# A change to a kernel

A Trainium2 kernel in raw Bass for eight cores. Each change is traced through the code before it is run; then its result is given, and at the end why.

## The inputs

From the reference program:

~~~python
kernel_name = 'mk_prb_d1_jaxref_1024_3e473a'
def setup_inputs(seed: int = 0):
    np.random.seed(seed)
    _w = jnp.asarray
    def _L0_attn_setup():
        import jax, jax.numpy as jnp
        import numpy as np
        B, N, D = (8, 2048, 1024)
        key = jax.random.key(seed)
        k1, k2, k3, k4 = jax.random.split(key, 4)
        data = jax.random.normal(k1, (B, N, D), dtype=jnp.float32)
        W1 = jax.random.normal(k2, (1, D), dtype=jnp.float32) * 0.02
        b1 = jnp.zeros((D,), dtype=jnp.float32)
        W2 = jax.random.normal(k3, (2 * D, D), dtype=jnp.float32) * 0.02
        return {'data': data, 'W1': W1, 'b1': b1, 'W2': W2}
    _L0_attn_in = _L0_attn_setup()
    def _L0_ffn_setup():
        import jax, jax.numpy as jnp
        import numpy as np
        D_MODEL, D_FF, RANK = (1024, 4096, 256)
        B, S = (4, 4096)
        key = jax.random.key(seed)
        ks = jax.random.split(key, 7)
        return {'x': jax.random.normal(ks[0], (B, S, D_MODEL), dtype=jnp.float32), 'U1': jax.random.normal(ks[1], (D_MODEL, RANK), dtype=jnp.float32) * 0.02, 'V1': jax.random.normal(ks[2], (RANK, D_FF), dtype=jnp.float32) * 0.02, 'b1': jnp.zeros((D_FF,), dtype=jnp.float32), 'U2': jax.random.normal(ks[3], (D_FF, RANK), dtype=jnp.float32) * 0.02, 'V2': jax.random.normal(ks[4], (RANK, D_MODEL), dtype=jnp.float32) * 0.02, 'b2': jnp.zeros((D_MODEL,), dtype=jnp.float32)}
    _L0_ffn_in = _L0_ffn_setup()
    _d = {
        "L0_attn_data": _L0_attn_in["data"],
        "L0_attn_W1": _L0_attn_in["W1"],
        "L0_attn_b1": _L0_attn_in["b1"],
        "L0_attn_W2": _L0_attn_in["W2"],
        "L0_ffn_U1": _L0_ffn_in["U1"],
        "L0_ffn_V1": _L0_ffn_in["V1"],
        "L0_ffn_b1": _L0_ffn_in["b1"],
        "L0_ffn_U2": _L0_ffn_in["U2"],
        "L0_ffn_V2": _L0_ffn_in["V2"],
        "L0_ffn_b2": _L0_ffn_in["b2"],
    }
    _x0 = _d["L0_attn_data"]
    _d["L0_attn_data"] = jax.random.normal(jax.random.fold_in(jax.random.key(seed), 1), (16, 2048, 1024), dtype=_x0.dtype)
    del _x0
    return _d
~~~

## The kernel

This version passes the check below.

~~~python
import numpy as np
import ml_dtypes
import concourse.bass as bass
import concourse.mybir as mybir
from contextlib import ExitStack
from concourse.bass_utils import run_bass_kernel_spmd
from concourse.alu_op_type import AluOpType
F32 = mybir.dt.float32
BF16 = mybir.dt.bfloat16
I32 = mybir.dt.int32
AFT = mybir.ActivationFunctionType
AX = mybir.AxisListType
MUL, ADD, SUB, MAX, MIN = (AluOpType.mult, AluOpType.add, AluOpType.subtract,
                           AluOpType.max, AluOpType.min)
NB = 2
SEQ = 2048
D = 1024
DC = 8
NT = 4
LAG = 3
ZCAP = 30.0
BATCHES = ((0, 2), (2, 4), (4, 8), (8, 12), (12, 16))
def ring_table():
    order = []
    for b in range(NB):
        order += [("sim", b, i, k) for i in range(16) for k in range(i // 4 + 1)]
        order += [("P", b, t, rc) for t in range(NT) for rc in range(2)]
        for t in range(NT):
            order += [("H", b, t, fc) for fc in range(32)]
            order += [("out", b, i, h) for i in range(4 * t, 4 * t + 4) for h in range(2)]
    at, freed, before = {}, [0] * 4, [None] * 4
    for n, key in enumerate(order):
        bank = n % 4
        at[key] = (bank, n // 4 + 1, before[bank])
        if key[0] == "out":
            _, b, i, h = key
            before[bank] = ("out", 2 * (16 * b + i) + h + 1)
        else:
            freed[bank] += 1
            before[bank] = ("s_free", freed[bank])
    return at
def chunk_numbers():
    at, n = {}, 0
    for b in range(NB):
        for i in range(16):
            for k in range(i // 4 + 1):
                at[b, i, k] = n
                n += 1
    return at
def build_program():
    nc = bass.Bass("TRN2", target_bir_lowering=False)
    es = ExitStack()
    x = nc.dram_tensor("x", [NB, SEQ, D], F32, kind="ExternalInput")
    W1 = nc.dram_tensor("W1", [128, 8], F32, kind="ExternalInput")
    b1 = nc.dram_tensor("b1", [128, 8], F32, kind="ExternalInput")
    W2 = nc.dram_tensor("W2", [2 * D, D], F32, kind="ExternalInput")
    U1 = nc.dram_tensor("U1", [D, 256], F32, kind="ExternalInput")
    V1 = nc.dram_tensor("V1", [256, 4096], F32, kind="ExternalInput")
    fb1 = nc.dram_tensor("fb1", [128, 32], F32, kind="ExternalInput")
    U2 = nc.dram_tensor("U2", [4096, 256], F32, kind="ExternalInput")
    V2 = nc.dram_tensor("V2", [256, D], F32, kind="ExternalInput")
    b2 = nc.dram_tensor("b2", [1, D], F32, kind="ExternalInput")
    idb = nc.dram_tensor("idb", [128, 128], BF16, kind="ExternalInput")
    out = nc.dram_tensor("out", [NB, SEQ, D], F32, kind="ExternalOutput")
    def sb(name, shape, dt=F32):
        return es.enter_context(nc.sbuf_tensor(name, shape, dt))
    def ps(name, shape, dt=F32):
        return es.enter_context(nc.psum_tensor(name, shape, dt))
    def sem(name):
        return es.enter_context(nc.semaphore("sem_" + name))
    w2sb = sb("w2sb", [128, 16 * 1024], BF16)
    u1sb = sb("u1sb", [128, 8 * 256], BF16)
    v1sb = sb("v1sb", [128, 2 * 4096], BF16)
    u2sb = sb("u2sb", [128, 32 * 256], BF16)
    v2sb = sb("v2sb", [128, 2 * 1024], BF16)
    xT = [sb(f"xT{i}", [128, 8 * 512], BF16) for i in range(5)]
    stage = sb("stage", [128, 12 * 1024])
    cf = [sb(f"cf{i}", [128, 8 * 512], BF16) for i in range(2)]
    xntok = [sb(f"xntok{i}", [128, 1024], BF16) for i in range(2)]
    hb = sb("hb", [128, 4 * 512], BF16)
    pT = [sb(f"pT{i}", [128, 2 * 512], BF16) for i in range(4)]
    b2b = sb("b2b", [128, 1024])
    bc = sb("bc", [128, 2048])
    identbf = sb("identbf", [128, 128], BF16)
    onesf = sb("onesf", [128, 128])
    w1c = sb("w1c", [128, 8])
    b1c = sb("b1c", [128, 8])
    fb1c = sb("fb1c", [128, 32])
    bnout = sb("bnout", [128, 4 * 12])
    mv = [sb(f"mv{i}", [128, 16 * 2]) for i in range(2)]
    a2 = sb("a2", [128, 32])
    i2 = sb("i2", [128, 32])
    y2 = sb("y2", [128, 32])
    t2 = sb("t2", [128, 32])
    nr = [sb(f"nr{i}", [128, 32]) for i in range(2)]
    biasn = [sb(f"biasn{i}", [128, 16]) for i in range(2)]
    rs3 = [sb(f"rs3{i}", [128, 16 * 3], BF16) for i in range(2)]
    cpart = sb("cpart", [128, 64])
    csum = sb("csum", [128, 16])
    cd = sb("cd", [128, 16])
    c3 = sb("c3", [128, 16 * 3], BF16)
    tiny = sb("tiny", [128, 2])
    hbf = [hb[:, i * 512:(i + 1) * 512] for i in range(4)]
    qT = hb[:, 0:1024]
    crows = hb[:, 1024:2048].bitcast(F32)
    slots = [stage[:, i * 1024:(i + 1) * 1024] for i in range(12)]
    z32 = [stage[:, (6 + 2 * h) * 1024:(8 + 2 * h) * 1024] for h in range(2)]
    zb = stage[:, 10 * 1024:12 * 1024].bitcast(BF16)
    sbank = [ps(f"s{i}", [128, 512]) for i in range(4)]
    qbank = [ps(f"q{i}", [128, 512]) for i in range(2)]
    tbank = [ps(f"tb{i}", [128, 512]) for i in range(2)]
    tbf = [t[:, :].bitcast(BF16) for t in tbank]
    const_in = sem("const_in")
    b2_in = sem("b2_in")
    x_full = [sem(f"x_full{i}") for i in range(12)]
    u1_in = sem("u1_in")
    v1_in = sem("v1_in")
    u2_in = sem("u2_in")
    w2_in = sem("w2_in")
    v2_in = sem("v2_in")
    set_done = sem("set_done")
    bn_done = [sem(f"bn_done{i}") for i in range(2)]
    v_col = sem("v_col")
    pre_sqrt = sem("pre_sqrt")
    sqrt_done = sem("sqrt_done")
    stat_done = [sem(f"stat_done{i}") for i in range(2)]
    r_split = [sem(f"r_split{i}") for i in range(2)]
    rb_full = sem("rb_full")
    rb_copied = sem("rb_copied")
    xn_full = [sem(f"xn_full{i}") for i in range(2)]
    tb_full = [sem(f"tb_full{i}") for i in range(2)]
    tb_free = [sem(f"tb_free{i}") for i in range(2)]
    s_full = [sem(f"s_full{i}") for i in range(4)]
    s_free = [sem(f"s_free{i}") for i in range(4)]
    c_split = sem("c_split")
    strips_full = sem("strips_full")
    strip0_copied = sem("strip0_copied")
    strips_copied = sem("strips_copied")
    cb_full = [sem(f"cb_full{i}") for i in range(2)]
    cb_copied = [sem(f"cb_copied{i}") for i in range(2)]
    z_ready = sem("z_ready")
    exp_done = sem("exp_done")
    ln_done = sem("ln_done")
    cf_done = sem("cf_done")
    q_full = [sem(f"q_full{i}") for i in range(2)]
    qc_done = [sem(f"qc_done{i}") for i in range(2)]
    res_ready = sem("res_ready")
    out_done = sem("out_done")
    st_done = [sem(f"st_done{i}") for i in range(4)]
    R = ring_table()
    CH = chunk_numbers()
    def slot_of(b, g):
        return xT[(4 * b + g) % 5]
    def tb_use(b, i):
        return 9 * b + i // 2 + 1
    def freed_before(e, key):
        _, _, prev = R[key]
        if prev is not None:
            what, value = prev
            e.wait_ge(out_done if what == "out" else s_free[R[key][0]], value)
    def bank_full(e, key):
        bank, n, _ = R[key]
        e.wait_ge(s_full[bank], n)
        return bank
    u1v = U1.rearrange("(c p) r -> p c r", p=128)
    v1v = V1.rearrange("(c p) f -> p c f", p=128)
    u2v = U2.rearrange("(c p) r -> p c r", p=128)
    v2v = V2.rearrange("(c p) d -> p c d", p=128)
    w2v = W2.rearrange("(c p) d -> p c d", p=128)
    b2bc, _ = bass.broadcast_tensor_aps(b2[0:1, :], b2b[:, :])
    def res_slot(n):
        return 2 + n % 4
    def sync_program(e):
        def tile_in(b, i, slot):
            e.dma_start(out=slots[slot], in_=x[b, i * 128:(i + 1) * 128, :]).then_inc(x_full[slot], 16)
        def residual(n):
            if n < 4:
                e.wait_ge(xn_full[0], 16)
            else:
                e.wait_ge(st_done[n % 4], 16 * (n // 4))
            tile_in(n // 16, n % 16, res_slot(n))
        for i in range(16):
            if i >= 12:
                e.wait_ge(xn_full[0], i - 12 + 1)
            tile_in(0, i, i % 12)
        for n in range(4):
            residual(n)
        for g in range(4):
            for j in range(4):
                if g == 0 and j < 2:
                    e.wait_ge(xn_full[0], 16)
                elif j < 2:
                    e.wait_ge(xn_full[1], 4 * g - 2 + j + 1)
                else:
                    e.wait_ge(bn_done[1], 4 * g + j - 2 + 1)
                tile_in(1, 4 * g + j, j % 2)
            for j in range(4):
                if j < 2:
                    e.wait_ge(bn_done[1], 4 * g + j + 2 + 1)
                else:
                    e.wait_ge(xn_full[1], 4 * g + j - 2 + 1)
                tile_in(1, 4 * g + j, j % 2)
            for n in range(4 * g + 4, 4 * g + 8):
                residual(n)
        for n in range(20, 32):
            residual(n)
    def tensor_program(e):
        def transposes(b, i):
            src, bank = xntok[i % 2], i % 2
            e.wait_ge(xn_full[b], i + 1)
            if tb_use(b, i) > 1:
                e.wait_ge(tb_free[bank], tb_use(b, i) - 1)
            for dc in range(DC):
                ins = e.transpose(tbf[bank][:, dc * 128:(dc + 1) * 128],
                                  src[:, dc * 128:(dc + 1) * 128], identbf[:, :])
            ins.then_inc(tb_full[bank], 1)
        def r_rows(b, n, j0, j1):
            e.wait_ge(r_split[b], n + 1)
            if 5 * b + n > 0:
                e.wait_ge(rb_copied, 5 * b + n)
            if b == 1:
                e.wait_ge(qc_done[1], n + 1)
            for j in range(j0, j1):
                for s in range(3):
                    ins = e.matmul(qbank[1][:, (j - j0) * 128:(j - j0 + 1) * 128],
                                   rs3[b][:, 3 * j + s:3 * j + s + 1].to_broadcast([128, 128]),
                                   identbf[:, :], start=(s == 0), stop=(s == 2))
            ins.then_inc(rb_full, 1)
        def column_sum(b, i, k, last):
            bank, _, _ = R["sim", b, i, k]
            e.wait_ge(s_free[bank], sims_freed[b, i, k])
            w = 512 if k < i // 4 else (i % 4) * 128
            e.matmul(qbank[0][32 * k:32 * k + 3, 0:w], rs3[b][:, 3 * i:3 * i + 3],
                     hbf[CH[b, i, k] % 4][:, 0:w], start=(i == 4 * k + 1), stop=last,
                     skip_group_check=True)
        def row_sums(b, g):
            e.wait_ge(c_split, 4 * b + g + 1)
            for jj in range(4):
                ins = e.matmul(qbank[0][32 * g:32 * g + 3, jj * 128:(jj + 1) * 128],
                               c3[:, 3 * (4 * g + jj):3 * (4 * g + jj) + 3], identbf[:, :],
                               start=False, stop=(g == 3 and jj == 3), skip_group_check=True)
            return ins
        def sims(b):
            pend = []
            for i in range(16):
                g = i // 4
                if b == 0:
                    if i == 0:
                        transposes(0, 0)
                        transposes(0, 1)
                        r_rows(0, 0, 0, 2)
                    if i == 2:
                        transposes(0, 2)
                        transposes(0, 3)
                        r_rows(0, 1, 2, 4)
                    if i == 4:
                        transposes(0, 4)
                        transposes(0, 5)
                        r_rows(0, 2, 4, 8)
                        transposes(0, 6)
                        transposes(0, 7)
                    if i == 7:
                        transposes(0, 8)
                        transposes(0, 9)
                    if i == 8:
                        r_rows(0, 3, 8, 12)
                        transposes(0, 10)
                        transposes(0, 11)
                    if i == 10:
                        transposes(0, 12)
                        transposes(0, 13)
                    if i == 11:
                        transposes(0, 14)
                        transposes(0, 15)
                    if i == 12:
                        r_rows(0, 4, 12, 16)
                e.wait_ge(tb_free[i % 2], tb_use(b, i))
                if i % 2 == 0 and i > 0:
                    e.wait_ge(tb_free[1], tb_use(b, i - 1))
                if b == 1 and i == 0:
                    e.wait_ge(qc_done[0], 4)
                own, s_ = slot_of(b, g), i % 4
                for k in range(g + 1):
                    key = ("sim", b, i, k)
                    bank = R[key][0]
                    freed_before(e, key)
                    w = 512 if k < g else (s_ + 1) * 128
                    other = slot_of(b, k)
                    for dc in range(DC):
                        ins = e.matmul(sbank[bank][:, 0:w],
                                       own[:, dc * 512 + s_ * 128:dc * 512 + (s_ + 1) * 128],
                                       other[:, dc * 512:dc * 512 + w],
                                       start=(dc == 0), stop=(dc == DC - 1))
                    ins.then_inc(s_full[bank], 1)
                    if len(pend) == 2:
                        column_sum(b, *pend.pop(0), False)
                    if k < g or s_ > 0:
                        pend.append((i, k))
                if s_ == 1 and g > 0:
                    row_sums(b, g - 1)
            return pend
        def project(b, t, rc):
            key = ("P", b, t, rc)
            bank = R[key][0]
            freed_before(e, key)
            src = slot_of(b, t)
            for dc in range(DC):
                ins = e.matmul(sbank[bank][:, :], u1sb[:, dc * 256 + rc * 128:dc * 256 + (rc + 1) * 128],
                               src[:, dc * 512:(dc + 1) * 512], start=(dc == 0), stop=(dc == DC - 1))
            ins.then_inc(s_full[bank], 1)
        def spread(b, g, ready, value, dst, done):
            e.wait_ge(ready, value)
            e.matmul(dst[:, :], onesf[32 * g:32 * g + 3, :], crows[32 * g:32 * g + 3, :],
                     start=True, stop=True).then_inc(done, 1)
        def hidden(b, t, fc):
            key = ("H", b, t, fc)
            bank = R[key][0]
            freed_before(e, key)
            for rc in range(2):
                ins = e.matmul(sbank[bank][:, :], v1sb[:, rc * 4096 + fc * 128:rc * 4096 + (fc + 1) * 128],
                               pT[t][:, rc * 512:(rc + 1) * 512], start=(rc == 0), stop=(rc == 1))
            ins.then_inc(s_full[bank], 1)
        def q_add(b, t, fc):
            bank = R["H", b, t, fc][0]
            e.wait_ge(s_free[bank], hidden_freed[b, t, fc])
            for rc in range(2):
                ins = e.matmul(qbank[rc][:, :], u2sb[:, fc * 256 + rc * 128:fc * 256 + (rc + 1) * 128],
                               hbf[fc % 4][:, :], start=(fc == 0), stop=(fc == 31))
                if fc == 31:
                    ins.then_inc(q_full[rc], 1)
        def ffn(b, t):
            for rc in range(2):
                bank = R["P", b, t, rc][0]
                e.wait_ge(s_free[bank], project_freed[b, t, rc])
            if b == 0 and t == 0:
                e.wait_ge(v1_in, 64)
            for fc in range(LAG):
                hidden(b, t, fc)
            for fc in range(32):
                if fc + LAG < 32:
                    hidden(b, t, fc + LAG)
                if fc == 0:
                    if t == 0:
                        e.wait_ge(strips_copied, 3 * (b + 1))
                        e.wait_ge(cb_copied[1], b + 1)
                        if b == 0:
                            e.wait_ge(u2_in, 64)
                    else:
                        e.wait_ge(qc_done[0], 4 * b + t)
                        e.wait_ge(qc_done[1], 4 * b + t)
                        if b == 0:
                            e.wait_ge(rb_copied, 5 + t)
                q_add(b, t, fc)
        def out_half(b, t, i, h):
            key = ("out", b, i, h)
            bank = R[key][0]
            freed_before(e, key)
            s_ = i % 4
            src, c = slot_of(b, t), cf[t % 2]
            for dc in range(DC):
                e.matmul(sbank[bank][:, :], src[:, dc * 512 + s_ * 128:dc * 512 + (s_ + 1) * 128],
                         w2sb[:, dc * 1024 + h * 512:dc * 1024 + h * 512 + 512],
                         start=(dc == 0), stop=False)
            e.wait_ge(cf_done, 2 * (4 * b + t) + 2)
            for dc in range(DC):
                e.matmul(sbank[bank][:, :], c[:, dc * 512 + s_ * 128:dc * 512 + (s_ + 1) * 128],
                         w2sb[:, (8 + dc) * 1024 + h * 512:(8 + dc) * 1024 + h * 512 + 512],
                         start=False, stop=False)
            e.wait_ge(qc_done[0], 4 * b + t + 1)
            e.wait_ge(qc_done[1], 4 * b + t + 1)
            for rc in range(2):
                ins = e.matmul(sbank[bank][:, :], qT[:, rc * 512 + s_ * 128:rc * 512 + (s_ + 1) * 128],
                               v2sb[:, rc * 1024 + h * 512:rc * 1024 + h * 512 + 512],
                               start=False, stop=(rc == 1))
            ins.then_inc(s_full[bank], 1)
        e.wait_ge(const_in, 64)
        e.wait_ge(set_done, 1)
        for b in range(NB):
            pend = sims(b)
            if b == 0:
                e.wait_ge(u1_in, 16)
            project(b, 0, 0)
            for i, k in pend:
                column_sum(b, i, k, True)
            project(b, 0, 1)
            row_sums(b, 3).then_inc(strips_full, 1)
            project(b, 1, 0)
            project(b, 1, 1)
            e.wait_ge(rb_copied, 5 if b == 0 else 9)
            spread(b, 0, strip0_copied, b + 1, qbank[1], cb_full[0])
            project(b, 2, 0)
            e.wait_ge(tb_free[0], tb_use(b, 14))
            spread(b, 1, strips_copied, 3 * b + 1, tbank[0], tb_full[0])
            project(b, 2, 1)
            e.wait_ge(tb_free[1], tb_use(b, 15))
            spread(b, 2, strips_copied, 3 * b + 2, tbank[1], tb_full[1])
            project(b, 3, 0)
            e.wait_ge(cb_copied[0], b + 1)
            spread(b, 3, strips_copied, 3 * b + 3, qbank[1], cb_full[1])
            project(b, 3, 1)
            for t in range(NT):
                ffn(b, t)
                if b == 0 and t == 0:
                    e.wait_ge(w2_in, 128)
                    e.wait_ge(v2_in, 16)
                for i in range(4 * t, 4 * t + 4):
                    out_half(b, t, i, 0)
                    if b == 0:
                        transposes(1, i)
                    out_half(b, t, i, 1)
                if b == 0:
                    r_rows(1, t, 4 * t, 4 * t + 4)
    sims_freed, project_freed, hidden_freed = {}, {}, {}
    count = [0] * 4
    for key in sorted((k for k in R if k[0] != "out"), key=lambda k: (R[k][1], R[k][0])):
        bank = R[key][0]
        count[bank] += 1
        {"sim": sims_freed, "P": project_freed, "H": hidden_freed}[key[0]][key[1:]] = count[bank]
    def vector_program(e):
        ncol = 0
        def after(ins):
            nonlocal ncol
            ncol += 1
            ins.then_inc(v_col, 1)
            return ncol
        def settle(ins):
            e.wait_ge(v_col, after(ins))
        def stats(b, i, slot, full):
            e.wait_ge(x_full[slot], full)
            o = bnout[:, 12 * (i % 4):12 * (i % 4) + 12]
            e.bn_stats(o[:, 0:6], slots[slot][:, 0:512])
            settle(e.bn_stats(o[:, 6:12], slots[slot][:, 512:1024]))
            e.bn_aggr(mv[b][:, 2 * i:2 * i + 2], o).then_inc(bn_done[b], 1)
        def column_math(b, n, j0, j1):
            m2 = mv[b][:, :].rearrange("p (i s) -> p i s", s=2)
            mean, var = m2[:, j0:j1, 0], m2[:, j0:j1, 1]
            u, sq = a2[:, j0:j1], a2[:, 16 + j0:16 + j1]
            ru, rs = i2[:, j0:j1], i2[:, 16 + j0:16 + j1]
            both = [v[:, :].rearrange("p (s i) -> p s i", s=2)[:, :, j0:j1] for v in (a2, i2, y2, t2, nr[b])]
            ab, ib, yb_, tb_, nb_ = both
            e.wait_ge(bn_done[b], j1)
            settle(e.tensor_scalar(out=u, in0=var, scalar1=1e-5, scalar2=None, op0=ADD))
            settle(e.reciprocal(ru, u))
            settle(e.tensor_tensor(out=t2[:, j0:j1], in0=var, in1=ru, op=MUL))
            settle(e.tensor_scalar(out=sq, in0=t2[:, j0:j1], scalar1=float(D), scalar2=1e-12, op0=MUL, op1=MAX))
            if b == 0:
                e.reciprocal(rs, sq).then_inc(pre_sqrt, 1)
                e.wait_ge(sqrt_done, n + 1)
                settle(e.tensor_tensor(out=tb_, in0=yb_, in1=yb_, op=MUL))
                settle(e.tensor_tensor(out=tb_, in0=tb_, in1=ab, op=MUL))
                settle(e.tensor_scalar(out=tb_, in0=tb_, scalar1=-0.5, scalar2=1.5, op0=MUL, op1=ADD))
                settle(e.tensor_tensor(out=nb_, in0=yb_, in1=tb_, op=MUL))
            else:
                a_int, y_int = ab.bitcast(I32), yb_.bitcast(I32)
                settle(e.tensor_scalar(out=y_int, in0=a_int, scalar1=1, scalar2=None,
                                       op0=AluOpType.arith_shift_right))
                settle(e.tensor_scalar(out=y_int, in0=y_int, scalar1=-1.0, scalar2=float(0x5f3759df),
                                       op0=MUL, op1=ADD))
                settle(e.tensor_scalar(out=ib, in0=ab, scalar1=-0.5, scalar2=None, op0=MUL))
                for it in range(3):
                    settle(e.tensor_tensor(out=tb_, in0=yb_, in1=yb_, op=MUL))
                    settle(e.tensor_tensor(out=tb_, in0=tb_, in1=ib, op=MUL))
                    settle(e.scalar_tensor_tensor(out=nb_ if it == 2 else yb_, in0=tb_, scalar=1.5, in1=yb_,
                                                  op0=ADD, op1=MUL))
            invs, r = nr[b][:, j0:j1], nr[b][:, 16 + j0:16 + j1]
            e.scalar_tensor_tensor(out=biasn[b][:, j0:j1], in0=mean, scalar=-1.0, in1=invs,
                                   op0=MUL, op1=MUL).then_inc(stat_done[b], 1)
            split3(r, t2[:, j0:j1], rs3[b], j0, j1).then_inc(r_split[b], 1)
        def split3(src, rest, dst, j0, j1):
            d = dst[:, :].rearrange("p (i s) -> p i s", s=3)
            settle(e.tensor_copy(d[:, j0:j1, 0], src))
            settle(e.tensor_tensor(out=rest, in0=src, in1=d[:, j0:j1, 0], op=SUB))
            settle(e.tensor_copy(d[:, j0:j1, 1], rest))
            return e.tensor_tensor(out=d[:, j0:j1, 2], in0=rest, in1=d[:, j0:j1, 1], op=SUB)
        def sim_row(b, i):
            g = i // 4
            for k in range(g + 1):
                bank = bank_full(e, ("sim", b, i, k))
                w = 512 if k < g else (i % 4 + 1) * 128
                if k == g:
                    e.wait_ge(rb_copied, copied_for(b, i))
                e.scalar_tensor_tensor(out=hbf[CH[b, i, k] % 4][:, 0:w], in0=sbank[bank][:, 0:w], scalar=0.0,
                                       in1=bc[:, k * 512:k * 512 + w], op0=MAX, op1=MUL,
                                       accum_out=cpart[:, 4 * i + k:4 * i + k + 1]).then_inc(s_free[bank], 1)
        def copied_for(b, i):
            if b == 1:
                return 9
            return next(n for n, (j0, j1) in enumerate(BATCHES) if i < j1) + 1
        def counter_part(b, g):
            cs = csum[:, 4 * g:4 * g + 4]
            bank = R["sim", b, 4 * g + 3, g][0]
            e.wait_ge(s_free[bank], sims_freed[b, 4 * g + 3, g])
            settle(e.tensor_reduce(out=cs, in_=cpart[:, 16 * g:16 * g + 16].rearrange("p (i k) -> p i k", k=4),
                                   op=ADD, axis=AX.X))
            settle(e.tensor_tensor(out=cs, in0=cs, in1=nr[b][:, 16 + 4 * g:16 + 4 * g + 4], op=MUL))
            split3(cs, cd[:, 4 * g:4 * g + 4], c3, 4 * g, 4 * g + 4).then_inc(c_split, 1)
        def soft_in(b, t, h):
            if t == 0:
                e.wait_ge(cb_copied[0], b + 1)
            elif t < 3:
                e.wait_ge(tb_free[t - 1], 9 * b + 9)
            else:
                e.wait_ge(cb_copied[1], b + 1)
            n = 2 * (4 * b + t) + h
            if n >= 2:
                e.wait_ge(ln_done, n - 1)
            for q in range(4):
                dc = 4 * h + q
                ins = e.tensor_scalar(out=z32[h][:, q * 512:(q + 1) * 512], in0=bc[:, t * 512:(t + 1) * 512],
                                      scalar1=w1c[:, dc:dc + 1], scalar2=b1c[:, dc:dc + 1], op0=MUL, op1=ADD)
            settle(ins)
            settle(e.tensor_copy(zb[:, h * 2048:(h + 1) * 2048], z32[h]))
            e.tensor_scalar(out=z32[h], in0=z32[h], scalar1=ZCAP, scalar2=None, op0=MIN).then_inc(z_ready, 1)
        def soft_out(b, t, h):
            n = 2 * (4 * b + t) + h
            e.wait_ge(ln_done, n + 1)
            c = cf[t % 2][:, h * 2048:(h + 1) * 2048]
            e.tensor_tensor(out=c, in0=c, in1=zb[:, h * 2048:(h + 1) * 2048], op=MAX).then_inc(cf_done, 1)
        def normalise(i):
            j = i % 4
            slot = j % 2
            e.wait_ge(x_full[slot], loads_before(i, True))
            e.wait_ge(stat_done[1], i // 4 + 1)
            e.wait_ge(tb_full[i % 2], tb_use(1, i - 2) if i >= 2 else tb_use(0, 14 + i))
            e.tensor_scalar(out=xntok[i % 2][:, :], in0=slots[slot], scalar1=nr[1][:, i:i + 1],
                            scalar2=biasn[1][:, i:i + 1], op0=MUL, op1=ADD).then_inc(xn_full[1], 1)
        def loads_before(i, again):
            g, j = i // 4, i % 4
            return 16 * (2 + 4 * g + (2 if again else 0) + j // 2 + 1)
        def out_tile(b, i):
            n = 16 * b + i
            e.wait_ge(res_ready, n + 1)
            for h in range(2):
                bank = bank_full(e, ("out", b, i, h))
                dst = slots[res_slot(n)][:, h * 512:(h + 1) * 512]
                e.tensor_tensor(out=dst, in0=sbank[bank][:, :], in1=dst, op=ADD).then_inc(out_done, 1)
        e.memset(onesf[:, :], 1.0)
        e.memset(cpart[:, :], 0.0).then_inc(set_done, 1)
        e.wait_ge(const_in, 64)
        e.wait_ge(set_done, 1)
        for b in range(NB):
            if b == 0:
                def st(i):
                    stats(0, i, i % 12, 16 * (i // 12 + 1))
                st(0)
                st(1)
                column_math(0, 0, 0, 2)
                st(2)
                st(3)
                column_math(0, 1, 2, 4)
                sim_row(0, 0)
                st(4)
                sim_row(0, 1)
                st(5)
                sim_row(0, 2)
                st(6)
                sim_row(0, 3)
                st(7)
                column_math(0, 2, 4, 8)
                st(8)
                st(9)
                sim_row(0, 4)
                counter_part(0, 0)
                st(10)
                sim_row(0, 5)
                st(11)
                column_math(0, 3, 8, 12)
                sim_row(0, 6)
                st(12)
                st(13)
                sim_row(0, 7)
                st(14)
                st(15)
                column_math(0, 4, 12, 16)
                sim_row(0, 8)
                counter_part(0, 1)
                for i in range(9, 13):
                    sim_row(0, i)
                counter_part(0, 2)
                for i in range(13, 16):
                    sim_row(0, i)
            else:
                for i in range(16):
                    sim_row(1, i)
                    if i in (4, 8, 12):
                        counter_part(1, i // 4 - 1)
            counter_part(b, 3)
            e.wait_ge(strips_full, b + 1)
            e.tensor_copy(crows[0:3, :], qbank[0][0:3, :]).then_inc(strip0_copied, 1)
            e.wait_ge(cb_full[0], b + 1)
            e.tensor_copy(bc[:, 0:512], qbank[1][:, :]).then_inc(cb_copied[0], 1)
            soft_in(b, 0, 0)
            soft_in(b, 0, 1)
            soft_out(b, 0, 0)
            soft_out(b, 0, 1)
            for t in range(NT):
                if t + 1 < NT:
                    soft_in(b, t + 1, 0)
                    soft_in(b, t + 1, 1)
                if b == 0:
                    for i in range(4 * t, 4 * t + 4):
                        stats(1, i, i % 2, loads_before(i, False))
                    column_math(1, t, 4 * t, 4 * t + 4)
                    normalise(4 * t)
                    normalise(4 * t + 1)
                e.wait_ge(q_full[0], 4 * b + t + 1)
                e.tensor_copy(qT[:, 0:512], qbank[0][:, :]).then_inc(qc_done[0], 1)
                out_tile(b, 4 * t)
                if b == 0:
                    normalise(4 * t + 2)
                out_tile(b, 4 * t + 1)
                if b == 0:
                    normalise(4 * t + 3)
                out_tile(b, 4 * t + 2)
                if t + 1 < NT:
                    soft_out(b, t + 1, 0)
                    soft_out(b, t + 1, 1)
                out_tile(b, 4 * t + 3)
    def scalar_program(e):
        def transposed(b, i):
            bank, s_ = i % 2, i % 4
            e.wait_ge(tb_full[bank], tb_use(b, i))
            dst = slot_of(b, i // 4)[:, :].rearrange("p (c f) -> p c f", c=8)
            e.copy(dst[:, :, s_ * 128:(s_ + 1) * 128],
                   tbf[bank].rearrange("p (c f) -> p c f", c=8)).then_inc(tb_free[bank], 1)
        def roots(n):
            j0, j1 = BATCHES[n]
            src, dst = [v[:, :].rearrange("p (s i) -> p s i", s=2)[:, :, j0:j1] for v in (i2, y2)]
            e.wait_ge(pre_sqrt, n + 1)
            e.activation(out=dst, in_=src, func=AFT.Sqrt).then_inc(sqrt_done, 1)
        def normalise(i):
            e.wait_ge(stat_done[0], next(n for n, (j0, j1) in enumerate(BATCHES) if i < j1) + 1)
            if i >= 2:
                e.wait_ge(tb_full[i % 2], tb_use(0, i - 2))
            e.activation(out=xntok[i % 2][:, :], in_=slots[i % 12], func=AFT.Identity,
                         scale=nr[0][:, i:i + 1], bias=biasn[0][:, i:i + 1]).then_inc(xn_full[0], 1)
        def r_copy(n, j0, j1):
            e.wait_ge(rb_full, n + 1)
            e.copy(bc[:, j0 * 128:j1 * 128], qbank[1][:, 0:(j1 - j0) * 128]).then_inc(rb_copied, 1)
        def projected(b, t):
            for rc in range(2):
                bank = bank_full(e, ("P", b, t, rc))
                e.copy(pT[t][:, rc * 512:(rc + 1) * 512], sbank[bank][:, :]).then_inc(s_free[bank], 1)
        def soft(b, t, h):
            n = 2 * (4 * b + t) + h
            e.wait_ge(z_ready, n + 1)
            e.activation(out=z32[h], in_=z32[h], func=AFT.Exp).then_inc(exp_done, 1)
            e.wait_ge(exp_done, n + 1)
            e.activation(out=cf[t % 2][:, h * 2048:(h + 1) * 2048], in_=z32[h], func=AFT.Ln,
                         bias=1.0).then_inc(ln_done, 1)
        def gelu_table():
            e.activation(out=tiny[:, 1:2], in_=tiny[:, 0:1], func=AFT.Gelu_apprx_tanh)
        for dst, src in ((identbf, idb), (w1c, W1), (b1c, b1), (fb1c, fb1)):
            e.dma_start(out=dst[:, :], in_=src[:, :]).then_inc(const_in, 16)
        e.dma_start(out=b2b[:, :], in_=b2bc).then_inc(b2_in, 16)
        e.wait_ge(set_done, 1)
        e.activation(out=tiny[:, 0:1], in_=onesf[:, 0:1], func=AFT.Copy)
        roots(0)
        normalise(0)
        normalise(1)
        transposed(0, 0)
        transposed(0, 1)
        r_copy(0, 0, 2)
        roots(1)
        normalise(2)
        normalise(3)
        transposed(0, 2)
        transposed(0, 3)
        r_copy(1, 2, 4)
        roots(2)
        normalise(4)
        normalise(5)
        transposed(0, 4)
        transposed(0, 5)
        r_copy(2, 4, 8)
        normalise(6)
        normalise(7)
        transposed(0, 6)
        transposed(0, 7)
        roots(3)
        normalise(8)
        normalise(9)
        transposed(0, 8)
        transposed(0, 9)
        normalise(10)
        r_copy(3, 8, 12)
        normalise(11)
        transposed(0, 10)
        transposed(0, 11)
        roots(4)
        normalise(12)
        normalise(13)
        transposed(0, 12)
        transposed(0, 13)
        normalise(14)
        normalise(15)
        transposed(0, 14)
        transposed(0, 15)
        r_copy(4, 12, 16)
        for b in range(NB):
            projected(b, 0)
            e.wait_ge(strips_full, b + 1)
            for g in range(1, 4):
                e.copy(crows[32 * g:32 * g + 3, :], qbank[0][32 * g:32 * g + 3, :]).then_inc(strips_copied, 1)
            projected(b, 1)
            for g in (1, 2):
                if g == 2:
                    bank = bank_full(e, ("P", b, 2, 0))
                    e.copy(pT[2][:, 0:512], sbank[bank][:, :]).then_inc(s_free[bank], 1)
                e.wait_ge(tb_full[g - 1], 9 * b + 9)
                e.copy(bc[:, g * 512:(g + 1) * 512], tbank[g - 1][:, :]).then_inc(tb_free[g - 1], 1)
            bank = bank_full(e, ("P", b, 2, 1))
            e.copy(pT[2][:, 512:1024], sbank[bank][:, :]).then_inc(s_free[bank], 1)
            soft(b, 0, 0)
            e.wait_ge(cb_full[1], b + 1)
            e.copy(bc[:, 1536:2048], qbank[1][:, :]).then_inc(cb_copied[1], 1)
            projected(b, 3)
            soft(b, 0, 1)
            for t in range(NT):
                gelu_table()
                for fc in range(32):
                    bank = bank_full(e, ("H", b, t, fc))
                    e.activation(out=hbf[fc % 4][:, :], in_=sbank[bank][:, :], func=AFT.Gelu_apprx_tanh,
                                 bias=fb1c[:, fc:fc + 1]).then_inc(s_free[bank], 1)
                e.wait_ge(q_full[1], 4 * b + t + 1)
                e.copy(qT[:, 512:1024], qbank[1][:, :]).then_inc(qc_done[1], 1)
                if t + 1 < NT:
                    soft(b, t + 1, 0)
                    soft(b, t + 1, 1)
                if b == 0:
                    for i in range(4 * t, 4 * t + 4):
                        transposed(1, i)
                    r_copy(5 + t, 4 * t, 4 * t + 4)
    def gpsimd_program(e):
        e.wait_ge(x_full[8], 16)
        e.dma_start(out=u1sb[:, :].rearrange("p (c r) -> p c r", c=8), in_=u1v).then_inc(u1_in, 16)
        for j in range(4):
            c, hh = j // 2, j % 2
            e.dma_start(out=v1sb[:, c * 4096 + hh * 2048:c * 4096 + (hh + 1) * 2048],
                        in_=v1v[:, c, hh * 2048:(hh + 1) * 2048]).then_inc(v1_in, 16)
        for j in range(4):
            e.dma_start(out=u2sb[:, j * 2048:(j + 1) * 2048].rearrange("p (c r) -> p c r", c=8),
                        in_=u2v[:, 8 * j:8 * (j + 1), :]).then_inc(u2_in, 16)
        for j in range(8):
            e.dma_start(out=w2sb[:, j * 2048:(j + 1) * 2048].rearrange("p (c r) -> p c r", c=2),
                        in_=w2v[:, 2 * j:2 * (j + 1), :]).then_inc(w2_in, 16)
        e.dma_start(out=v2sb[:, :].rearrange("p (c r) -> p c r", c=2), in_=v2v).then_inc(v2_in, 16)
        e.wait_ge(b2_in, 16)
        def add_b2(n):
            slot = res_slot(n)
            e.wait_ge(x_full[slot], 16 * ((2 if slot < 4 else 1) + n // 4 + 1))
            e.tensor_tensor(out=slots[slot], in0=slots[slot], in1=b2b[:, :], op=ADD).then_inc(res_ready, 1)
        add_b2(0)
        add_b2(1)
        for n in range(32):
            if n + 2 < 32:
                add_b2(n + 2)
            e.wait_ge(out_done, 2 * (n + 1))
            e.dma_start(out=out[n // 16, (n % 16) * 128:(n % 16 + 1) * 128, :],
                        in_=slots[res_slot(n)]).then_inc(st_done[n % 4], 16)
        for k in range(4):
            e.wait_ge(st_done[k], 16 * 8)
    with nc.Block() as block:
        @block.tensor
        def _(e):
            tensor_program(e)
        @block.vector
        def _(e):
            vector_program(e)
        @block.scalar
        def _(e):
            scalar_program(e)
        @block.gpsimd
        def _(e):
            gpsimd_program(e)
        @block.sync
        def _(e):
            sync_program(e)
    es.close()
    return nc
def kernel(L0_attn_data, L0_attn_W1, L0_attn_b1, L0_attn_W2,
           L0_ffn_U1, L0_ffn_V1, L0_ffn_b1, L0_ffn_U2, L0_ffn_V2, L0_ffn_b2):
    n = 8
    def h(a):
        a = np.asarray(a)
        assert a.dtype == np.float32, a.dtype
        return a
    xfull = np.ascontiguousarray(h(L0_attn_data))
    com = {
        "W1": np.ascontiguousarray(h(L0_attn_W1).reshape(8, 128).T),
        "b1": np.ascontiguousarray(h(L0_attn_b1).reshape(8, 128).T),
        "W2": np.ascontiguousarray(h(L0_attn_W2)),
        "U1": np.ascontiguousarray(h(L0_ffn_U1)),
        "V1": np.ascontiguousarray(h(L0_ffn_V1)),
        "fb1": np.ascontiguousarray(h(L0_ffn_b1).reshape(32, 128).T),
        "U2": np.ascontiguousarray(h(L0_ffn_U2)),
        "V2": np.ascontiguousarray(h(L0_ffn_V2)),
        "b2": np.ascontiguousarray(h(L0_ffn_b2).reshape(1, 1024)),
        "idb": np.eye(128, dtype=np.float32).astype(ml_dtypes.bfloat16),
    }
    nc = build_program()
    in_maps = [dict(com, x=np.ascontiguousarray(xfull[2 * c:2 * c + 2])) for c in range(n)]
    res = run_bass_kernel_spmd(nc, in_maps, core_ids=list(range(n)))
    return np.concatenate([res.results[c]["out"] for c in range(n)], axis=0)
~~~

## The check

Each version is built for the chip and then run in the instruction-level simulator with its race detector on. The run must end, and the outputs must be finite and agree with the reference within bounds. A version can fail by a data race, a semaphore race, a deadlock, NaN or inf, wrong values, a read of memory that it has not written, or a refusal by the build. The simulator fills memory that was never written with NaN and refuses most reads of bytes that still belong to an earlier tile. The race detector takes semaphore waits and drains, with what follows from them, as order. Queue order serves between TensorE's matmuls and transposes, except in the row-tile case below; on another engine it does not order a compute instruction's write after an earlier compute instruction's read, whatever the distance. It also counts as data races, when nothing orders them, two engines on one PSUM bank and 32-partition quadrant, reads included; two matmuls from different row tiles of one tiling mode into one bank and quadrant; and two Pool instructions in which different Q7 cores both read or both write the same 16 partitions, the cores being counted from each operand's start partition. A wait on an engine's compute instruction covers its earlier compute instructions. Most reads of SBUF or PSUM bytes last written under another tensor's name are refused, padding included.

## Change 1, to the kernel above

~~~diff
--- before.py
+++ after.py
@@ -130,6 +130,7 @@
     xn_full = [sem(f"xn_full{i}") for i in range(2)]
     tb_full = [sem(f"tb_full{i}") for i in range(2)]
     tb_free = [sem(f"tb_free{i}") for i in range(2)]
+    turned = [sem(f"turned{i}") for i in range(2)]
     s_full = [sem(f"s_full{i}") for i in range(4)]
     s_free = [sem(f"s_free{i}") for i in range(4)]
     c_split = sem("c_split")
@@ -152,7 +153,10 @@
     def slot_of(b, g):
         return xT[(4 * b + g) % 5]
     def tb_use(b, i):
-        return 9 * b + i // 2 + 1
+        assert b == 0
+        return i // 2 + 1
+    def tb_spread(b):
+        return 9 + b
     def freed_before(e, key):
         _, _, prev = R[key]
         if prev is not None:
@@ -173,6 +177,14 @@
     def sync_program(e):
         def tile_in(b, i, slot):
             e.dma_start(out=slots[slot], in_=x[b, i * 128:(i + 1) * 128, :]).then_inc(x_full[slot], 16)
+        def turn(i):
+            e.wait_ge(xn_full[1], i + 1)
+            if i == 4 * (i // 4) and i > 0:
+                e.wait_ge(out_done, 2 * i)
+            s_ = i % 4
+            dst = slot_of(1, i // 4)[:, :].rearrange("p (c f) -> p c f", c=8)
+            e.dma_start_transpose(out=dst[:, :, s_ * 128:(s_ + 1) * 128],
+                                  in_=xntok[i % 2][:, :]).then_inc(turned[i % 2], 16)
         def residual(n):
             if n < 4:
                 e.wait_ge(xn_full[0], 16)
@@ -195,12 +207,15 @@
                     e.wait_ge(bn_done[1], 4 * g + j - 2 + 1)
                 tile_in(1, 4 * g + j, j % 2)
             for j in range(4):
+                if j == 2:
+                    turn(4 * g)
+                    turn(4 * g + 1)
                 if j < 2:
                     e.wait_ge(bn_done[1], 4 * g + j + 2 + 1)
-                else:
-                    e.wait_ge(xn_full[1], 4 * g + j - 2 + 1)
                 tile_in(1, 4 * g + j, j % 2)
             for n in range(4 * g + 4, 4 * g + 8):
+                if n < 4 * g + 6:
+                    turn(n - 2)
                 residual(n)
         for n in range(20, 32):
             residual(n)
@@ -274,9 +289,12 @@
                         transposes(0, 15)
                     if i == 12:
                         r_rows(0, 4, 12, 16)
-                e.wait_ge(tb_free[i % 2], tb_use(b, i))
-                if i % 2 == 0 and i > 0:
-                    e.wait_ge(tb_free[1], tb_use(b, i - 1))
+                if b == 0:
+                    e.wait_ge(tb_free[i % 2], tb_use(b, i))
+                    if i % 2 == 0 and i > 0:
+                        e.wait_ge(tb_free[1], tb_use(b, i - 1))
+                else:
+                    e.wait_ge(turned[i % 2], 16 * (i // 2 + 1))
                 if b == 1 and i == 0:
                     e.wait_ge(qc_done[0], 4)
                 own, s_ = slot_of(b, g), i % 4
@@ -389,10 +407,10 @@
             e.wait_ge(rb_copied, 5 if b == 0 else 9)
             spread(b, 0, strip0_copied, b + 1, qbank[1], cb_full[0])
             project(b, 2, 0)
-            e.wait_ge(tb_free[0], tb_use(b, 14))
+            e.wait_ge(tb_free[0], tb_spread(b) - 1)
             spread(b, 1, strips_copied, 3 * b + 1, tbank[0], tb_full[0])
             project(b, 2, 1)
-            e.wait_ge(tb_free[1], tb_use(b, 15))
+            e.wait_ge(tb_free[1], tb_spread(b) - 1)
             spread(b, 2, strips_copied, 3 * b + 2, tbank[1], tb_full[1])
             project(b, 3, 0)
             e.wait_ge(cb_copied[0], b + 1)
@@ -405,8 +423,6 @@
                     e.wait_ge(v2_in, 16)
                 for i in range(4 * t, 4 * t + 4):
                     out_half(b, t, i, 0)
-                    if b == 0:
-                        transposes(1, i)
                     out_half(b, t, i, 1)
                 if b == 0:
                     r_rows(1, t, 4 * t, 4 * t + 4)
@@ -498,7 +514,7 @@
             if t == 0:
                 e.wait_ge(cb_copied[0], b + 1)
             elif t < 3:
-                e.wait_ge(tb_free[t - 1], 9 * b + 9)
+                e.wait_ge(tb_free[t - 1], tb_spread(b))
             else:
                 e.wait_ge(cb_copied[1], b + 1)
             n = 2 * (4 * b + t) + h
@@ -521,7 +537,10 @@
             slot = j % 2
             e.wait_ge(x_full[slot], loads_before(i, True))
             e.wait_ge(stat_done[1], i // 4 + 1)
-            e.wait_ge(tb_full[i % 2], tb_use(1, i - 2) if i >= 2 else tb_use(0, 14 + i))
+            if i >= 2:
+                e.wait_ge(turned[i % 2], 16 * (i // 2))
+            else:
+                e.wait_ge(tb_full[i], tb_use(0, 14 + i))
             e.tensor_scalar(out=xntok[i % 2][:, :], in0=slots[slot], scalar1=nr[1][:, i:i + 1],
                             scalar2=biasn[1][:, i:i + 1], op0=MUL, op1=ADD).then_inc(xn_full[1], 1)
         def loads_before(i, again):
@@ -707,7 +726,7 @@
                 if g == 2:
                     bank = bank_full(e, ("P", b, 2, 0))
                     e.copy(pT[2][:, 0:512], sbank[bank][:, :]).then_inc(s_free[bank], 1)
-                e.wait_ge(tb_full[g - 1], 9 * b + 9)
+                e.wait_ge(tb_full[g - 1], tb_spread(b))
                 e.copy(bc[:, g * 512:(g + 1) * 512], tbank[g - 1][:, :]).then_inc(tb_free[g - 1], 1)
             bank = bank_full(e, ("P", b, 2, 1))
             e.copy(pT[2][:, 512:1024], sbank[bank][:, :]).then_inc(s_free[bank], 1)
@@ -728,8 +747,6 @@
                     soft(b, t + 1, 0)
                     soft(b, t + 1, 1)
                 if b == 0:
-                    for i in range(4 * t, 4 * t + 4):
-                        transposed(1, i)
                     r_copy(5 + t, 4 * t, 4 * t + 4)
     def gpsimd_program(e):
         e.wait_ge(x_full[8], 16)
~~~

### Trace

**Step 1. The diff.**
- A new semaphore pair `turned[0..1]`.
- `tb_use` is limited to batch 0, and `tb_spread(b)` = 9 + b is new.
- `turn(i)` on the sync queue is a DMA transpose from `xntok[i % 2]` into `slot_of(1, i // 4)`, adding 16 to `turned[i % 2]`.
- The sync loop places `turn(4g)` and `turn(4g+1)` before the reload at j = 2, and `turn(4g+2)` and `turn(4g+3)` before residuals 4g+4 and 4g+5. The `xn_full[1]` wait of j ≥ 2 goes.
- `sims(1)` waits on `turned`. The spread waits, `soft_in` and the scalar's spread copies use `tb_spread`.
- `transposes(1, i)` leaves TensorE and `transposed(1, i)` leaves ScalarE.
- The vector `normalise` waits on `turned[i % 2]` ≥ 16·(i//2), or on `tb_full[i]` for i < 2.

**Step 2. Are the `tbank` counts still right?**
Batch 0 has 8 transposes per bank. The spread is use 9, and batch 1's spread is use 10. The tensor waits `tb_free` ≥ 8, then 9. The scalar waits `tb_full` ≥ 9, then 10. `soft_in` waits `tb_free` ≥ 9, then 10. No call of `tb_use` with b = 1 remains: `transposes` and `transposed` are called with 0 only, the use in `sims` is under `if b == 0`, the vector `normalise` uses `tb_use(0, 14 + i)` = 8, and the scalar `normalise` uses `tb_use(0, i - 2)`. The assert never fires.

**Step 3. Destination reuse.**
`slot_of(1, g)` is `xT[(4 + g) % 5]`: g = 0 gives `xT[4]`, g = 1 `xT[0]`, g = 2 `xT[1]`, g = 3 `xT[2]`. Batch 0 used `xT[0..3]`. Can the DMA overwrite `xT[0]` while `out_half(0, 0, ...)` still reads it?
`turn(4)` has `e.wait_ge(out_done, 8)`. Eight increments are tiles 0 to 3, both halves, and each add waited on `s_full` from the last matmul of that half. So t = 0's reads are finished. For i = 8 the value is 16 (t = 1, `xT[1]`), and for i = 12 it is 24 (t = 2, `xT[2]`). Turns 5, 6 and 7 follow on the same sequencer after that wait. `hidden` reads `pT`, and the projections and sims of batch 0 come before any out half. `xT[4]` has no earlier user.

**Step 4. Source reuse.**
`turn(i)` waits `xn_full[1]` ≥ i + 1, so the vector write has landed. `normalise(2)` rewrites `xntok[0]` after `turned[0]` ≥ 16, which is `turn(0)` in full. `normalise(4)` needs 32, meaning `turn(2)`. `normalise(15)` needs `turned[1]` ≥ 112, meaning turns 1 to 13. `normalise(0)` and `normalise(1)` need the eighth `tb_full`, the last PE read of each buffer.

**Step 5. Could two DMAs share one `turned` semaphore in flight?**
`turn(2)` waits for `xn_full[1]` ≥ 3, hence for `normalise(2)`, which itself waited `turned[0]` ≥ 16. Increments on one semaphore are therefore strictly serial. Turns 0 and 1 can overlap, on separate semaphores. The DMA page warns of corruption between transposes on different streams; all of these come from SP, one stream, and no other transposing DMA or remote write exists.

**Step 6. Sync order and deadlock, g = 0.**
The stat loads wait `bn_done[1]` 1 and 2, then the reloads of tiles 0 and 1 wait 3 and 4. `turn(0)` and `turn(1)` need `normalise(0)` and `normalise(1)`, which stand on the vector queue before the `q_full` wait and need nothing later on the sync queue than those reloads. Then `tile_in(1, 2, 0)` goes; slot 0's reader is finished since `xn_full[1]` ≥ 2, and the same wait covers slot 1 for tile 3. `turn(2)` needs `normalise(2)`, which follows `out_tile(0, 0)`. That tile needs `res_ready` ≥ 1, from residual 0 loaded long before.
Does residual 4, now behind `turn(2)`, starve anything? GpSimd needs it at `add_b2(4)`, after stores 0 and 1. `out_tile(2)` and `out_tile(3)` need `add_b2(2)` and `add_b2(3)`, which precede `add_b2(4)`. `turn(3)` needs `normalise(3)`, after `out_tile(1)`. Residuals 6 and 7 need stores 2 and 3, behind `add_b2(4)` and `add_b2(5)`, whose loads are already issued. No cycle.

**Step 7. Middle and last trips.**
For g = 1, the first loads wait `xn_full[1]` ≥ 3 and 4, already met. `turn(4)` needs `normalise(4)`, which comes before any out tile of t = 1, plus `out_done` 8, which precedes it on the vector queue. For g = 3, n runs 16 to 19, so `turn(14)` and `turn(15)` precede residuals 16 and 17. `normalise(14)` follows `out_tile(0, 12)`, and residual 12 was loaded in g = 2. `add_b2(16)` comes after store 13, and `out_tile(14)` and `out_tile(15)` need only earlier adds. It ends.

**Step 8. Readers in `sims(1)`.**
For i = 0 the wait is `turned[0]` ≥ 16, for i = 1 `turned[1]` ≥ 16, for i = 7 `turned[1]` ≥ 64, for i = 15 `turned[1]` ≥ 128 = 8·16. The diagonal chunk reads columns up to (s_+1)·128, rows already waited for at this or a previous i on this engine. `project(1, t)` and `out_half(1, ...)` come after all 16. Dropping the old extra wait for row i − 1 loses nothing.

**Step 9. What did the removed blocks order besides?**
TensorE loses `xn_full[1]` and `tb_free` waits. `r_rows(1, t)` has its own `r_split[1]`, `rb_copied` and `qc_done[1]` waits. `r_copy(5 + t)` overwrites `bc[t]`; `r_split` is incremented after `soft_in(0, t)` on the vector queue, so those reads are covered. The `tbank` spread of batch 1 waits `tb_free` ≥ 9, the scalar's copy of the previous spread.

**Step 10. Is the operand legal?**
The source is `[128, 1024]` BF16 in SBUF and the destination is SBUF viewed as `[128, 8, 128]`. The dtype is 2-byte, the partitions a multiple of 16, offsets s_·256 bytes and chunk pitch 1024 bytes, both multiples of 32, and the issuer is SP, a HWDGE queue. Dim 0 alone steps partitions. The values wanted are out[p, c, f] = in[f, 128c + p]. The Trainium skill does not say how a three-dimensional destination of the transposing DMA is ordered; chunk-major is the natural reading, and shapes agree in element count. This remains the one open point; another ordering would give wrong values, and a rank check would give a refusal.

**Step 11. Weighing.**
Every buffer handover has a counted wait, and the sync order has no cycle. The riskiest new access is the DMA write into `xT[0]`, `xT[1]` and `xT[2]`, closed by `e.wait_ge(out_done, 2 * i)`. What doubt remains lies in the form of the transposing DMA's destination. The forecast is a pass.

Verdict before the run: it passes the check (chance of passing: 80 in 100).

### Result

The version passed the check. It also gave the right result on a Trainium2 chip.

## Why change 1 passed

A near version failed with a semaphore race:

~~~text
SemaphoreRace: PE (I-2744) waits for semaphore $137 sem_turned >= 240, which can be met by SP (I-6669) (incremented it to 240) and also by SP (I-6673) (incremented it to 256): on hardware the wait may pass after either.
~~~

From that version to this one:

~~~diff
--- before.py
+++ after.py
@@ -131,5 +131,5 @@
     tb_full = [sem(f"tb_full{i}") for i in range(2)]
     tb_free = [sem(f"tb_free{i}") for i in range(2)]
-    turned = sem("turned")
+    turned = [sem(f"turned{i}") for i in range(2)]
     s_full = [sem(f"s_full{i}") for i in range(4)]
     s_free = [sem(f"s_free{i}") for i in range(4)]
@@ -185,5 +185,5 @@
             dst = slot_of(1, i // 4)[:, :].rearrange("p (c f) -> p c f", c=8)
             e.dma_start_transpose(out=dst[:, :, s_ * 128:(s_ + 1) * 128],
-                                  in_=xntok[i % 2][:, :]).then_inc(turned, 16)
+                                  in_=xntok[i % 2][:, :]).then_inc(turned[i % 2], 16)
         def residual(n):
             if n < 4:
@@ -295,5 +295,5 @@
                         e.wait_ge(tb_free[1], tb_use(b, i - 1))
                 else:
-                    e.wait_ge(turned, 16 * (i + 1))
+                    e.wait_ge(turned[i % 2], 16 * (i // 2 + 1))
                 if b == 1 and i == 0:
                     e.wait_ge(qc_done[0], 4)
@@ -539,5 +539,5 @@
             e.wait_ge(stat_done[1], i // 4 + 1)
             if i >= 2:
-                e.wait_ge(turned, 16 * (i - 1))
+                e.wait_ge(turned[i % 2], 16 * (i // 2))
             else:
                 e.wait_ge(tb_full[i], tb_use(0, 14 + i))
~~~

The change could most easily have broken at the completion count of two transposing DMAs in flight at once. `turn(14)` and `turn(15)` are issued with only `residual(16)` between them, and `turn(15)` waits only for `normalise(15)`, which follows `turn(13)`, not `turn(14)`.

The near version had one `turned`: `normalise(15)` waited for 16·14 = 224, and PE's wait for row 14 was 16·15 = 240. The message says exactly that 240 can be met by either of two SP increments, 240 and 256. Turns are issued in order and each adds 16, so these are the fifteenth and sixteenth, `turn(14)` and `turn(15)`.

In this version `.then_inc(turned[i % 2], 16)` separates them. `turned[0]` gets only even turns and `turned[1]` only odd ones. Each `turn(i + 2)` waits `xn_full[1]` for `normalise(i + 2)`, which waits `turned[i % 2]` for turn i in full. One semaphore therefore never has two turns in flight, and row 14 waits `turned[0]` ≥ 128 = 8·16.

The rule against a wait that different increments can meet is the check's and the message's. The DMA page gives the chip's side: two DMAs in flight sharing a semaphore can fill each other's count, so each in-flight slot needs its own.

The trace in hindsight. Step 5 decided it: "Turns 0 and 1 can overlap, on separate semaphores" is the very property whose lack failed the near version, and its chain through `normalise(2)` and `turned[0]` ≥ 16 holds for every later pair. The counts recompute: 112 for `normalise(15)`, 64 and 128 in step 8, `out_done` 8, 16 and 24 in step 3. Step 10 rested on a guess, "chunk-major is the natural reading"; the check and the chip run settle that the form is accepted and the values right.

To carry over. When an engine's work moves to DMAs that overlap in pairs, check that each in-flight buffer has its own completion semaphore and that its next DMA is issued only after a wait on the previous one's full count.
